# Pool's early residual-weight schedule before the expert loop, and the PE warm-up matmul counts around routing

A Trainium2 kernel in raw Bass, reviewed for correctness before it was run.

## The reference

~~~python
import numpy as np
import jax
import jax.numpy as jnp
def _softmax(x, axis=-1):
    return jax.nn.softmax(x, axis=axis)
def _gelu(x):
    return jax.nn.gelu(x, approximate=True)
def _silu(x):
    return jax.nn.silu(x)
def _sigmoid(x):
    return jax.nn.sigmoid(x)
def _layernorm(x, axis=-1, eps=1e-05):
    m = jnp.mean(x, axis=axis, keepdims=True)
    v = jnp.var(x, axis=axis, keepdims=True)
    return (x - m) / jnp.sqrt(v + eps)
def _scatter_add(tgt, idx, src, axis=0):
    return tgt.at[idx].add(src)
def _segment_sum(src, seg, n):
    return jax.ops.segment_sum(src, seg, n)
kernel_name = 'mk_flamingo_gated_d1_seqx_r4_bbd7c3'
def setup_inputs(seed: int=0):
    np.random.seed(seed)
    _w = jnp.asarray
    def _rec_inputs():
        import jax
        import jax.numpy as jnp
        _rk = jax.random.key(seed)
        x = 7.22e-05 + 1 * jax.random.normal(jax.random.fold_in(_rk, 1), (8, 256, 256), jnp.float32)
        _lenS = 256 - jax.random.randint(jax.random.fold_in(_rk, 7), (8,), 0, max(1, 256 // 4) + 1, jnp.int32)
        _lenS2 = 120 - jax.random.randint(jax.random.fold_in(_rk, 8), (8,), 0, max(1, 120 // 4) + 1, jnp.int32)
        _ctx_1024P = jax.random.normal(jax.random.fold_in(_rk, 11), (8, 16, 256), jnp.float32)
        _ctx_1024c = jax.random.dirichlet(jax.random.fold_in(_rk, 511), 0.3 * jnp.ones((16,), jnp.float32), (8, 120))
        _ctx_1024t = jnp.einsum('bsk,bkd->bsd', _ctx_1024c, _ctx_1024P)
        _ctx_1024t = _ctx_1024t * jax.lax.rsqrt(jnp.mean(jnp.square(_ctx_1024t)) + 1e-12) * 0.953939
        ctx_1024 = -1.52775e-05 + 0.999936 * (_ctx_1024t + 0.3 * jax.random.normal(jax.random.fold_in(_rk, 611), (8, 120, 256), jnp.float32))
        _g = jax.random.normal(jax.random.fold_in(_rk, 9001), (2, 1), jnp.float32)
        _g = jnp.sign(_g) * jnp.maximum(jnp.abs(_g), 1.0) + (_g == 0) * 1.0
        g_xattn = _g[0]
        g_ffn = _g[1]
        return (x, ctx_1024, g_xattn, g_ffn)
    x, ctx_1024, g_xattn, g_ffn = _rec_inputs()
    def _L0_xattn_setup():
        import jax, jax.numpy as jnp
        import numpy as np
        HIDDEN = 256
        key = jax.random.key(seed)
        ks = jax.random.split(key, 8)
        s = 1.0 / np.sqrt(HIDDEN)
        return {'query': jax.random.normal(ks[0], (8, 256, HIDDEN), dtype=jnp.float32), 'ref': jax.random.normal(ks[1], (8, 1024, HIDDEN), dtype=jnp.float32), 'Wq': jax.random.normal(ks[2], (HIDDEN, HIDDEN), dtype=jnp.float32) * s, 'bq': jax.random.normal(ks[3], (HIDDEN,), dtype=jnp.float32) * s, 'Wk': jax.random.normal(ks[4], (HIDDEN, HIDDEN), dtype=jnp.float32) * s, 'bk': jax.random.normal(ks[5], (HIDDEN,), dtype=jnp.float32) * s, 'Wv': jax.random.normal(ks[6], (HIDDEN, HIDDEN), dtype=jnp.float32) * s, 'bv': jax.random.normal(ks[7], (HIDDEN,), dtype=jnp.float32) * s}
    _L0_xattn_all = _L0_xattn_setup()
    _L0_xattn_in = {k: v for k, v in _L0_xattn_all.items() if k in ('Wq', 'bq', 'Wk', 'bk', 'Wv', 'bv')}
    del _L0_xattn_all
    def _L0_ffn_setup():
        import jax, jax.numpy as jnp
        import numpy as np
        S, B, H, I, E = (128, 2, 256, 704, 8)
        key = jax.random.key(seed)
        ks = jax.random.split(key, 5)
        return {'hidden_states': jax.random.normal(ks[0], (S, B, H), dtype=jnp.float32), 'router_w': jax.random.normal(ks[1], (E, H), dtype=jnp.float32) * 0.02, 'gate_w': jax.random.normal(ks[2], (E, I, H), dtype=jnp.float32) * 0.02, 'up_w': jax.random.normal(ks[3], (E, I, H), dtype=jnp.float32) * 0.02, 'down_w': jax.random.normal(ks[4], (E, H, I), dtype=jnp.float32) * 0.02}
    _L0_ffn_all = _L0_ffn_setup()
    _L0_ffn_in = {k: v for k, v in _L0_ffn_all.items() if k in ('router_w', 'gate_w', 'up_w', 'down_w')}
    del _L0_ffn_all
    return {'x': x, 'ctx_1024': ctx_1024, 'g_xattn': g_xattn, 'g_ffn': g_ffn, 'L0_xattn_Wq': _L0_xattn_in['Wq'], 'L0_xattn_bq': _L0_xattn_in['bq'], 'L0_xattn_Wk': _L0_xattn_in['Wk'], 'L0_xattn_bk': _L0_xattn_in['bk'], 'L0_xattn_Wv': _L0_xattn_in['Wv'], 'L0_xattn_bv': _L0_xattn_in['bv'], 'L0_ffn_router_w': _L0_ffn_in['router_w'], 'L0_ffn_gate_w': _L0_ffn_in['gate_w'], 'L0_ffn_up_w': _L0_ffn_in['up_w'], 'L0_ffn_down_w': _L0_ffn_in['down_w']}
def reference(x, ctx_1024, g_xattn, g_ffn, L0_xattn_Wq, L0_xattn_bq, L0_xattn_Wk, L0_xattn_bk, L0_xattn_Wv, L0_xattn_bv, L0_ffn_router_w, L0_ffn_gate_w, L0_ffn_up_w, L0_ffn_down_w):
    import jax
    import jax.numpy as jnp
    def _L0_xattn_ref(query, ref, Wq, bq, Wk, bk, Wv, bv):
        import jax, jax.numpy as jnp
        import numpy as np
        HIDDEN = 256
        norm_fact = 1.0 / np.sqrt(HIDDEN).astype(np.float32)
        Q = query @ Wq + bq
        K = ref @ Wk + bk
        V = ref @ Wv + bv
        scores = jnp.einsum('bqh,bkh->bqk', Q, K)
        attn = jax.nn.softmax(scores, axis=-1) * norm_fact
        return jnp.einsum('bqk,bkh->bqh', attn, V)
    def _L0_ffn_ref(hidden_states, router_w, gate_w, up_w, down_w):
        import jax, jax.numpy as jnp
        import numpy as np
        S, B, H, I, E = (128, 2, 256, 704, 8)
        router_logits = jnp.einsum('sbh,eh->sbe', hidden_states, router_w)
        routing_indices = jnp.argmax(router_logits, axis=-1)
        out = jnp.zeros_like(hidden_states)
        for e in range(E):
            mask = (routing_indices == e)[..., None]
            xe = jnp.where(mask, hidden_states, 0.0)
            g = jnp.einsum('sbh,ih->sbi', xe, gate_w[e])
            u = jnp.einsum('sbh,ih->sbi', xe, up_w[e])
            ye = jnp.einsum('sbi,hi->sbh', jax.nn.silu(g) * u, down_w[e])
            out = out + jnp.where(mask, ye, 0.0)
        return out
    x = x + jnp.tanh(g_xattn[0]) * _L0_xattn_ref(_layernorm(x, axis=-1), ctx_1024, L0_xattn_Wq, L0_xattn_bq, L0_xattn_Wk, L0_xattn_bk, L0_xattn_Wv, L0_xattn_bv)
    x = x + jnp.tanh(g_ffn[0]) * _L0_ffn_ref(_layernorm(x, axis=-1), L0_ffn_router_w, L0_ffn_gate_w, L0_ffn_up_w, L0_ffn_down_w)
    return x
_drawn_inputs = setup_inputs
def setup_inputs(seed=0):
    import zlib
    import numpy as np
    out = dict(_drawn_inputs(seed))
    spreads = {}
    factors = {'L0_xattn_bq': 7.236, 'L0_xattn_bk': 8.0, 'L0_xattn_bv': 8.0}
    for name, (base, spread) in spreads.items():
        noise = np.random.default_rng([zlib.crc32(name.encode()), seed]).standard_normal(out[name].shape)
        drawn = base * np.exp(spread * noise) if base else spread * noise
        out[name] = jnp.asarray(drawn.astype(out[name].dtype))
    for name, factor in factors.items():
        out[name] = (out[name] * factor).astype(out[name].dtype)
    return out
~~~

## The kernel before

This version passed the check below.

Parts that the change does not touch are left out, as marked.

~~~python
from contextlib import ExitStack
import concourse.bass as bass
from concourse import mybir
F32 = mybir.dt.float32
F32R = mybir.dt.float32r
BF16 = mybir.dt.bfloat16
I32 = mybir.dt.int32
U32 = mybir.dt.uint32
ALU = mybir.AluOpType
ACT = mybir.ActivationFunctionType
AX_X = mybir.AxisListType.X
P = 128
B, S, H = 8, 256, 256
K = 120
N = B * S
E, I = 8, 704
C = H // P
TB = S // P
KB = K + 1
W = H + E
SLOTS = 4
HAND_GU, HAND_D = 1, 2
NTOK = N // P
CI = (I + P - 1) // P
LAST = I - (CI - 1) * P
HALF = I // 2
GU = C * 2 * I
SIDE = I + LAST
ROW = SIDE + I
SPLIT = 3
THIRD = 4
RAW = 2
G = 336
BL = (G + P - 1) // P
BLOCK = tuple(min(P, G - P * k) for k in range(BL))
SIZES = (2 * P, 2 * P + 16, G)
FULL = BL - 1
MORE = (N - 1) // G
NP = E + MORE
NT = E * BL
NX = MORE * BL
SEATS = 5
AHEAD = 2
ORDER = (CI - 1,) + tuple(range(CI - 1))
PARTS = 2 * (CI - 1) + 1
EPS = 1e-5
MAGIC = 0x5F3759DF
NORM = H ** -0.5
def flamingo_moe(nc, x, ctxT, g_x, g_f, WqT, WkT, Wv, bv, WrT, Wgu, Wd, WdL, out):
    with ExitStack() as stack:
        def sb(name, shape, dt=F32):
            return stack.enter_context(nc.sbuf_tensor(name, shape, dt))
        def sem(name):
            return stack.enter_context(nc.semaphore(name))
        rows = nc.dram_tensor("x1_rows", (N + 1, H), F32, kind="Internal").ap()
# ... lines 56 to 77 left out
        MT = sb("MT", [P, C, H])
        negc = sb("negc", [P, C])
        wqbk = sb("wqbk", [P, C])
        A = sb("A", [P, C, B, K + E])
# ... lines 82 to 103 left out
        with ExitStack() as early:
            def sb_early(name, shape):
                return early.enter_context(nc.sbuf_tensor(name, shape, F32))
# ... lines 107 to 204 left out
        ps = stack.enter_context(nc.psum_tensor("ps", [P, 8, 512], F32))
# ... lines 206 to 296 left out
        REST = slice(FULL * P, G)
        TURNED = ps[:, 6, 0:C * FULL * P].rearrange("p (c t) -> p c t", c=C)
# ... lines 299 to 319 left out
        ALL = slice(0, NTOK)
        OWN = 3
        FIRST, HERE = slice(0, 2 * TB), slice(2 * TB, TB * (OWN + 1))
        AWAY = slice(TB * (OWN + 1), NTOK)
        A_BANK = (0, 1, 4, 5)
# ... lines 325 to 376 left out
                sp.wait_ge(a_hg, j - RAW + 1 - HAND_GU)
                e = sp.value_load(expert_x[0:1, j - E:j - E + 1], min_val=0, max_val=E - 1)
                one = bass.ds(e, 1)
                load_gu(j, Wgu[one].rearrange("o p n -> (o p) n"))
                load_d(j, Wd[one].rearrange("o p n -> (o p) n"), WdL[one].rearrange("o p n -> (o p) n"))
            surplus(sp, "sp", run)
            def sent(r):
                def both_of(first):
                    third(sp, "sp", sizes[r + SEATS], lambda: sp.wait_ge(d_scat[r], 16 * (first + BL)),
                          lambda: sp.wait_ge(d_scat[r], 16 * (first + FULL)))
                if r + SEATS < E:
                    third(sp, "sp", sizes[r], lambda: both_of(BL), lambda: both_of(FULL))
                else:
                    third(sp, "sp", sizes[r], lambda: sp.wait_ge(d_scat[r], 16 * BL),
                          lambda: sp.wait_ge(d_scat[r], 16 * FULL))
            for r in (3, 4, 0, 1, 2):
                sent(r)
        @block.gpsimd
        def _(pool):
            kinds = [
                lambda: pool.memset(ident[:], 0.0),
                lambda: pool.memset(tri[:], 1.0),
                lambda: pool.memset(ones_b[:], 1.0),
                lambda: pool.memset(xn[:, :, :, H - 1:H], 1.0),
                lambda: pool.memset(mean_w, 1.0 / H),
            ]
            for make in kinds:
                make().then_inc(k_pool, 1)
            fl = dict(allow_small_or_imprecise_dtypes=True)
            pool.wait_ge(k_pool, 5)
            pool.affine_select(out=ident[:], in_=ident[:], compare_op=ALU.not_equal, fill=1.0, base=0,
                               pattern=[[-1, P]], channel_multiplier=1).then_inc(k_pool, 1)
            pool.affine_select(out=tri[:], in_=tri[:], compare_op=ALU.is_gt, fill=0.0, base=0,
                               pattern=[[1, P]], channel_multiplier=-1).then_inc(k_pool, 1)
            pool.iota(iota_p[:], pattern=[[0, 1]], base=0, channel_multiplier=1, **fl).then_inc(k_pool, 1)
            pool.iota(iota_lo[:], pattern=[[1, P]], base=0, channel_multiplier=0, **fl).then_inc(k_pool, 1)
            pool.iota(iota_w[:].rearrange("p a b -> p (a b)"), pattern=[[-1, E]], base=E, channel_multiplier=0, **fl).then_inc(k_pool, 1)
            pool.iota(iota_t[:].rearrange("p a b -> p (a b)"), pattern=[[1, NTOK]], base=-NTOK, channel_multiplier=0, **fl).then_inc(k_pool, 1)
            pool.iota(bounds[:].rearrange("p a b -> p (a b)"), pattern=[[G, MORE]], base=G, channel_multiplier=0, **fl).then_inc(k_pool, 1)
            def low_gu_chunk(j, c, pieces):
                if j >= HAND_GU:
                    pool.wait_ge(a_hg, j + 1 - HAND_GU)
                raw, hi, lo = raw_of(j, c), halves(j, 0, c), halves(j, 1, c)
                for n in range(pieces):
                    where = (slice(None), n // 2, n % 2) if pieces > 1 else slice(None)
                    pool.tensor_tensor(lo[where], raw[where], hi[where].bitcast(F32), ALU.subtract)
                if c == C - 1:
                    pool.tensor_tensor(tails(j, 1), raw_tails(j), tails(j, 0).bitcast(F32), ALU.subtract).then_inc(p_lg, 1)
            def low_gu(j, pieces):
                for c in range(C):
                    low_gu_chunk(j, c, pieces)
            def low_d(j, pieces):
                if j >= HAND_D:
                    pool.wait_ge(a_hd, j + 1 - HAND_D)
                raw = raw_d[:, room_d(j)]
                for c in range(0, CI, CI // pieces):
                    some = slice(c, c + CI // pieces)
                    ins = pool.tensor_tensor(wd[:, j % SPLIT, some, 1, :], raw[:, some, :],
                                             wd[:, j % SPLIT, some, 0, :].bitcast(F32), ALU.subtract)
                ins.then_inc(p_ld, 1)
            linked = [0]
            def link(ins):
                linked[0] += 1
                ins.then_inc(p_chain, 1)
                pool.wait_ge(p_chain, linked[0])
            pool.wait_ge(d_bv, 16)
            pool.wait_ge(a_tg, 2)
            pool.wait_ge(a_u, 2)
            pool.tensor_scalar(V[96:P], bvb[96:P].unsqueeze(1).to_broadcast([P - 96, SLOTS, W]), tgn[96:P, 0:1], None,
                               ALU.mult).then_inc(p_vb, 1)
            pool.wait_ge(p_vb, 1)
            pool.wait_ge(v_guess1, 1)
            newton(pool, link, mv1[:, AWAY, 0], rs1[:, AWAY], nm1[:, AWAY], AWAY).then_inc(p_st1, 1)
            def own_d(e):
                pool.wait_ge(d_d[e], 48)
                link(pool.tensor_copy(wd[:, e % SPLIT, :, 0, :], raw_d[:, room_d(e)]))
                low_d(e, 3)
            def own_gu(e):
                pool.wait_ge(d_gu[e], 16)
                for c in range(C):
                    pool.tensor_copy(halves(e, 0, c), raw_of(e, c))
                link(pool.tensor_copy(tails(e, 0), raw_tails(e)))
                low_gu(e, 4)
            own_d(0)
            own_gu(0)
            own_d(1)
            pool.wait_ge(t_a, 4)
            pool.iota(iota_hi.rearrange("p (e k) t -> p e k t", e=E), pattern=[[NTOK, E], [1, BL], [0, NTOK]], base=0, channel_multiplier=0, **fl).then_inc(k_pool, 1)
            for par in range(2):
                pool.wait_ge(d_row[par], 16 * (B // 2))
            pool.wait_ge(d_zrow, 16)
            pool.wait_ge(v_tab, 1)
            def fetch(j, k, signal):
                pool.indirect_dma_start(
                    out=seat(j, k), out_offset=None, in_=rows,
                    in_offset=bass.IndirectOffsetOnAxis(ap=index(j, k), axis=0)).then_inc(signal, 16)
            def send(j, k, signal):
                if k < FULL:
                    pool.wait_ge(v_out, FULL * j + k + 1)
                else:
                    pool.wait_ge(v_out3, j + 1)
                pool.indirect_dma_start(
                    out=out, out_offset=bass.IndirectOffsetOnAxis(ap=index(j, k), axis=0),
                    in_=seat(j, k), in_offset=None, bounds_check=N - 1,
                    oob_is_err=False).then_inc(signal, 16)
            def sent(r):
                def both_of(first):
                    third(pool, "pool", sizes[r + SEATS], lambda: pool.wait_ge(d_scat[r], 16 * (first + BL)),
                          lambda: pool.wait_ge(d_scat[r], 16 * (first + FULL)))
                if r + SEATS < E:
                    third(pool, "pool", sizes[r], lambda: both_of(BL), lambda: both_of(FULL))
                else:
                    third(pool, "pool", sizes[r], lambda: pool.wait_ge(d_scat[r], 16 * BL),
                          lambda: pool.wait_ge(d_scat[r], 16 * FULL))
            def gather_full(j):
                r = j % SEATS
                if j >= SEATS:
                    third(pool, "pool", sizes[j - SEATS], lambda: pool.wait_ge(d_scat[r], 16 * BL),
                          lambda: pool.wait_ge(d_scat[r], 16 * FULL))
                for k in range(FULL):
                    fetch(j, k, d_gath[r][k])
            def gather_rest(j):
                if j == 0:
                    pool.wait_ge(v_used, 1)
                sizes.append(count(pool, j))
                third(pool, "pool", sizes[j], lambda: fetch(j, FULL, d_rest[j % SEATS]))
            def scatter_full(j):
                for k in range(FULL):
                    send(j, k, d_scat[j % SEATS])
            def scatter_rest(j):
                third(pool, "pool", sizes[j], lambda: send(j, FULL, d_scat[j % SEATS]))
            sizes = []
            for j in range(AHEAD):
                gather_full(j)
                gather_rest(j)
            low_gu(1, 1)
            low_gu_chunk(SPLIT - 1, 0, 1)
            low_gu_chunk(SPLIT - 1, 1, 1)
            gather_full(AHEAD)
            low_d(SPLIT - 1, 1)
            gather_rest(AHEAD)
            for j in range(1, E - AHEAD):
                gather_full(j + AHEAD)
                low_gu_chunk(j + AHEAD, 0, 1)
                scatter_full(j - 1)
                low_gu_chunk(j + AHEAD, 1, 1)
                gather_rest(j + AHEAD)
                scatter_rest(j - 1)
                low_d(j + AHEAD, 1)
            for j in range(E - AHEAD - 1, E):
                scatter_full(j)
                scatter_rest(j)
            def run(j):
                if j == E:
                    pool.wait_ge(p_lg, E)
                    pool.iota(iota_x[:].rearrange("p (e k) t -> p e k t", e=MORE), pattern=[[NTOK, MORE], [1, BL], [0, NTOK]], base=0, channel_multiplier=0, **fl)
                    pool.iota(iota_k[:].rearrange("p a b -> p (a b)"), pattern=[[1, MORE]], base=0, channel_multiplier=0, **fl).then_inc(p_more, 1)
                    pool.wait_ge(v_where, 1)
                    for r in range(SEATS):
                        sent(r)
                if j >= E + SEATS:
                    pool.wait_ge(d_more_out, 16 * BL * (j - SEATS - E + 1))
                for k in range(BL):
                    fetch(j, k, d_more_in)
                low_gu(j, 1)
                low_d(j, 1)
                for k in range(BL):
                    send(j, k, d_more_out)
            surplus(pool, "pool", run)
        @block.scalar
        def _(act):
            rv = rows[0:N].rearrange("(b t p) h -> b p t h", p=P, t=TB)
            for c in range(C):
                act.dma_start(wqT[:, c, :], WqT[P * c:P * c + P, :]).then_inc(d_wq[c], 16)
            act.dma_start(xin[:, TB:2 * TB, :], x[1].rearrange("(t p) h -> p t h", p=P)).then_inc(d_x[1], 16)
            cv = ctxT.rearrange("(c p) n -> p c n", c=C)
            for n in range(2):
                act.dma_start(ctx_sb[:, :, 480 * n:480 * n + 480], cv[:, :, 480 * n:480 * n + 480]).then_inc(d_ctx[n], 16)
            act.dma_start(gates[0:1, 0:1], g_x).then_inc(d_g, 16)
            act.dma_start(gates[0:1, 1:2], g_f).then_inc(d_g, 16)
            act.dma_start(bvb[:, 0:H], bv.to_broadcast([P, H])).then_inc(d_bv, 16)
            for m in range(C):
                act.wait_ge(t_mt, m + 1)
                act.activation(negc[:, m:m + 1], ps[:, 4 + m, H - 1:H], ACT.Copy, scale=-1.0).then_inc(a_neg, 1)
                act.activation(MT[:, m, H - 1:H], ps[:, 4 + m, H:H + 1], ACT.Copy)
                act.wait_ge(a_neg, m + 1)
                act.activation(MT[:, m, 0:H - 1], ps[:, 4 + m, 0:H - 1], ACT.Identity,
                               bias=negc[:, m:m + 1]).then_inc(a_mt, 1)
            def norm1(i):
                if i <= OWN:
                    act.wait_ge(v_st1, 1 if i < 2 else 2)
                else:
                    act.wait_ge(p_st1, 1)
                if i >= 2:
                    act.wait_ge(t_t1, i - 1)
                for k in range(TB):
                    t = TB * i + k
                    ins = act.activation(xn[:, i % 2, k, 0:H - 1], xin[:, t, 0:H - 1], ACT.Identity,
                                         scale=rs1[:, t:t + 1], bias=nm1[:, t:t + 1])
                ins.then_inc(a_xn, 1)
            def scored(q):
                n, m = q // 2, q % 2
                act.wait_ge(t_a, q + 1)
                act.activation(A[:, m, 4 * n:4 * n + 4, 0:K], ps[:, A_BANK[q], 0:480].rearrange("p (b k) -> p b k", k=K), ACT.Identity,
                               scale=-1.0, bias=wqbk[:, m:m + 1]).then_inc(a_a, 1)
            def turned1(i):
                act.wait_ge(t_t1, i + 1)
                if i:
                    act.wait_ge(t_s, i)
                act.activation(xnT[:].rearrange("p c s -> p (c s)"), ps[:, 0, :], ACT.Copy).then_inc(a_xnT, 1)
            def exps(i):
                act.wait_ge(v_max, i + 1)
                if i >= 2:
                    act.wait_ge(t_t2, i - 1)
                    act.wait_ge(v_x1, i - 1)
                for k in range(TB):
                    t, at = TB * i + k, TB * (i % 2) + k
                    ins = act.activation(prob[:, at, 0:K], scores_of(i)[:, k, 0:K], ACT.Exp, scale=-1.0,
                                         bias=negmax[:, t:t + 1], accum_out=prob[:, at, K:KB])
                ins.then_inc(a_exp, 1)
            def turned2(i):
                act.wait_ge(t_t2, i + 1)
                if i:
                    act.wait_ge(t_pv, i)
                act.activation(pT[:], ps[0:KB, 3, 0:S], ACT.Copy).then_inc(a_pT, 1)
            def turned_wv(c):
                act.wait_ge(t_wvt, c + 1)
                act.activation(wvT[:, c, 0:H], ps[:, 2 + c, 0:H], ACT.Copy).then_inc(a_wvt, 1)
            def turned_bv():
                act.wait_ge(t_wvt, C + 1)
                act.activation(wvT[:, :, H:H + P], ps[:, 3, 0:C * P].rearrange("p (c n) -> p c n", c=C), ACT.Copy).then_inc(a_wvt, 1)
            def high(src, dst):
                return act.activation(dst, src, ACT.Copy)
            def high_gu(j, part, parts):
                c = part * C // parts
                some = slice(None) if parts == C else slice(part % 2, part % 2 + 1)
                high(raw_of(j, c)[:, some], halves(j, 0, c)[:, some])
                if part == parts - 1:
                    high(raw_tails(j), tails(j, 0)).then_inc(a_hg, 1)
            def high_d(j, part, parts):
                size = CI // parts
                some = slice(size * part, size * (part + 1))
                last = high(raw_d[:, room_d(j), some, :], wd[:, j % SPLIT, some, 0, :])
                if part == parts - 1:
                    last.then_inc(a_hd, 1)
            def split_first_gu(e):
                act.wait_ge(d_gu[e], 16)
                for part in range(2):
                    high_gu(e, part, 2)
            act.wait_ge(t_wqbk, 1)
            act.activation(wqbk[:], ps[:, 6, 0:C], ACT.Copy, scale=-1.0).then_inc(a_wqbk, 1)
            for c in range(C):
                turned_wv(c)
            norm1(0)
            act.wait_ge(a_wqbk, 1)
            scored(0)
            scored(1)
            turned1(0)
            norm1(1)
            act.wait_ge(t_tg, 1)
            act.activation(tg[:], ps[:, 7, 0:2], ACT.Tanh, scale=float(H)).then_inc(a_tg, 1)
            act.wait_ge(a_tg, 1)
            act.activation(tgn[:], tg[:, 0:1], ACT.Copy, scale=NORM).then_inc(a_tg, 1)
            turned_bv()
            exps(0)
            turned1(1)
            act.wait_ge(t_u, 1)
            act.activation(wv[:, :, H:W], ps[:, 7, 16:16 + C * E].rearrange("p (c e) -> p c e", c=C), ACT.Copy).then_inc(a_u, 1)
            scored(2)
            norm1(2)
            act.wait_ge(t_u, 2)
# ... lines 648 to 785 left out
        def _(pe):
# ... lines 787 to 800 left out
                    if q == 0:
                        pe.wait_ge(a_mt, c + 1)
                    last = pe.matmul(ps[:, A_BANK[q], 0:480], MT[:, c, P * m:P * m + P], ctx_sb[:, c, 480 * n:480 * n + 480],
                                     start=(c == 0), stop=(c == C - 1))
                last.then_inc(t_a, 1)
            def router_mean():
                pe.wait_ge(d_wr, 32)
                pe.wait_ge(k_pool, 5)
                pe.wait_ge(a_wqbk, 1)
                for c in range(C):
                    last = pe.matmul(ps[:, 6, 8:8 + E], mean_w, wrT[:, c, :], start=(c == 0), stop=(c == C - 1))
                last.then_inc(t_wr, 1)
            def turn_wv():
                pe.wait_ge(d_wv, 16)
                pe.wait_ge(k_pool, 6)
                for c in range(C):
                    for m in range(C):
                        last = pe.transpose(ps[:, 2 + c, P * m:P * m + P], wv[:, m, P * c:P * c + P], ident[:])
                    last.then_inc(t_wvt, 1)
            def turn_bv():
                pe.wait_ge(d_bv, 16)
                pe.wait_ge(a_wvt, C)
                for c in range(C):
                    last = pe.transpose(ps[:, 3, P * c:P * c + P], bvb[:, P * c:P * c + P], ident[:])
                last.then_inc(t_wvt, 1)
            def router_values(m):
                if m == 0:
                    pe.wait_ge(v_wrc, 1)
                    pe.wait_ge(a_wvt, C)
                    pe.wait_ge(a_tg, 1)
                elif m == C:
                    pe.wait_ge(a_wvt, C + 1)
                    pe.wait_ge(a_u, 1)
                for c in range(C):
                    last = pe.matmul(ps[:, 7, 16 + E * m:16 + E * m + E], wvT[:, c, P * m:P * m + P], wrc[:, c, :],
                                     start=(c == 0), stop=(c == C - 1))
                if m:
                    last.then_inc(t_u, 1)
            def turn1(i):
                pe.wait_ge(a_xn, i + 1)
                if i:
                    pe.wait_ge(a_xnT, i)
                for k in range(TB):
                    for c in range(C):
                        last = pe.transpose(ps[:, 0, S * c + P * k:S * c + P * k + P],
                                            xn[:, i % 2, k, P * c:P * c + P], ident[:])
                last.then_inc(t_t1, 1)
            def context(i):
                if i:
                    pe.wait_ge(v_v, i)
                else:
                    pe.wait_ge(a_u, 1)
                    pe.wait_ge(v_wrc, 1)
                for c in range(C):
                    last = pe.matmul(ps[0:K, 6, 0:W], ctx_sb[:, c, K * i:K * i + K], wv[:, c, :],
                                     start=(c == 0), stop=(c == C - 1))
                last.then_inc(t_v, 1)
            def scores(i):
                pe.wait_ge(a_xnT, i + 1)
                if i == 0:
                    pe.wait_ge(a_wvt, 1)
                    pe.wait_ge(v_ax, 1)
                elif i == 1:
                    pe.wait_ge(a_u, 2)
                else:
                    pe.wait_ge(a_exp, i - 1)
                for k in range(TB):
                    for c in range(C):
                        last = pe.matmul(scores_of(i)[:, k, :], xnT[:, c, P * k:P * k + P],
                                         A[:, c, i, :], start=(c == 0), stop=(c == C - 1))
                last.then_inc(t_s, 1)
            def turn2(i):
                pe.wait_ge(a_exp, i + 1)
                if i:
                    pe.wait_ge(a_pT, i)
                else:
                    pe.wait_ge(a_wvt, C + 1)
                for k in range(TB):
                    last = pe.transpose(ps[0:KB, 3, P * k:P * k + P], prob[:, TB * (i % 2) + k, :], ident[:])
                last.then_inc(t_t2, 1)
            def values(i):
                pe.wait_ge(a_pT, i + 1)
                pe.wait_ge(v_v, i + 1)
                if i:
                    pe.wait_ge(v_vr, i)
                else:
                    pe.wait_ge(a_a, 4)
                for k in range(TB):
                    last = pe.matmul(ps[:, 4 + k, 0:W], pT[:, P * k:P * k + P], V[0:KB, i % SLOTS, :],
                                     start=True, stop=True)
                last.then_inc(t_pv, 1)
            def query_bias():
                pe.wait_ge(v_wqx, 2)
                for m in range(C):
                    for c in range(C):
                        last = pe.matmul(ps[:, 6, m:m + 1], wqx[:, c, P * m:P * m + P], wkT[:, c, H:H + 1],
                                         start=(c == 0), stop=(c == C - 1))
                last.then_inc(t_wqbk, 1)
            def spread_gates():
                pe.wait_ge(d_g, 32)
                pe.wait_ge(k_pool, 5)
                pe.matmul(ps[:, 7, 0:2], mean_w[0:1, :], gates[0:1, :], start=True, stop=True).then_inc(t_tg, 1)
            query_bias()
            for _ in range(5):
                pe.matmul(ps[:, 7, 0:2 * H], quiet[:, 0:P], quiet[:], start=True, stop=True)
            turn_wv()
            score_weights(0)
            score_weights(1)
            router_mean()
            pe.wait_ge(k_pool, 12)
            pe.wait_ge(a_a, 1)
            turn1(0)
            spread_gates()
            pe.wait_ge(a_a, 2)
            scores(0)
            turn_bv()
            turn1(1)
            for m in range(C):
                router_values(m)
            score_weights(2)
            router_values(C)
            score_weights(3)
            context(0)
            for i in range(B):
                turn2(i)
                if i + 1 < B:
                    scores(i + 1)
                if i + 2 < B:
                    turn1(i + 2)
                values(i)
                if i + 1 < B:
                    context(i + 1)
            def spin(n):
                for _ in range(n):
                    pe.matmul(ps[:, 1, 0:P], ones_b[:], tri[:], start=True, stop=True)
            spin(28)
            pe.wait_ge(v_sort, 1)
            pe.matmul(ps[:, 0, 0:(NTOK + 1) * E], tri[:], oh[:].rearrange("p t e -> p (t e)"), start=True, stop=False,
                      skip_group_check=True)
            for t in range(NTOK):
                last = pe.matmul(ps[:, 0, E * (t + 1):E * (NTOK + 1)].rearrange("p (t e) -> p t e", e=E), ones_b[:],
                                 oh[:, t:t + 1, :].to_broadcast([P, NTOK - t, E]), start=False, stop=(t == NTOK - 1),
                                 skip_group_check=True)
            last.then_inc(t_rk, 1)
            spin(52)
            pe.wait_ge(v_lo, 1)
            pe.wait_ge(a_lo, 1)
            for t in range(NTOK):
                last = pe.matmul(ps[:, 2, 0:2 * NT], ohlo[:, t, :], uv[:, :, :, t].rearrange("p a n -> p (a n)"),
                                 start=(t == 0), stop=(t == NTOK - 1))
            last.then_inc(t_tab, 1)
            pe.wait_ge(v_used, 1)
            sizes = [count(pe, 0), count(pe, 1)]
            spin(110)
            def turn_x(j, n_tokens):
                if j:
                    pe.wait_ge(v_xhT, j)
                for k in range(FULL):
                    pe.wait_ge(a_xh, FULL * j + k + 1)
                    for c in range(C):
                        last = pe.transpose(TURNED[:, c, P * k:P * k + P], xh[:, k, P * c:P * c + P], ident[:])
                last.then_inc(t_tx, 1)
                def turn_rest():
                    if j > 1:
                        pe.wait_ge(v_out3, j - 1)
                    if j:
                        pe.wait_ge(v_xhT3, j)
                    pe.wait_ge(a_xh3, j + 1)
                    size = BLOCK[FULL]
                    for c in range(C):
                        last = pe.transpose(TURNED3[:, c, :], xh[0:size, FULL, P * c:P * c + P], ident[0:size, 0:size])
                    last.then_inc(t_tx3, 1)
                third(pe, "pe", n_tokens, turn_rest, lambda: pe.sem_inc(t_tx3, 1))
            PASSES = [(0, 0), (0, 1), (1, 0)]
            def product(j, i, kind, bank, n):
                for c in range(C):
                    for w_part, x_part in PASSES:
                        last = pe.matmul(ps[:, bank, 0:n], weights(j, w_part, c, i, kind), xhT[:, j % 2, x_part, c, 0:n],
                                         start=(c == 0 and (w_part, x_part) == PASSES[0]),
                                         stop=(c == C - 1 and (w_part, x_part) == PASSES[-1]))
                return last
            def up(j, s, n):
                q = CI * j + s
                i = chunk(q)
                if s == 0 and n > SIZES[0]:
                    pe.wait_ge(v_xhT3, j + 1)
                if q >= 2:
                    pe.wait_ge(a_sg, q - 1)
                if i < CI - 1:
                    product(j, i, 0, gate_bank(q), n).then_inc(t_gu, 1)
                    if q >= 3:
                        pe.wait_ge(v_hT, q - 2)
                    product(j, i, 1, up_bank(q), n).then_inc(t_gu, 1)
                else:
                    if q >= 3:
                        pe.wait_ge(v_hT, q - 2)
                    product(j, i, 0, up_bank(q), n).then_inc(t_gu, 2)
            def down(j, n_tokens):
                pe.wait_ge(p_ld, j + 1)
                if j:
                    pe.wait_ge(v_out, FULL * j)
                    pe.wait_ge(v_out3, j)
                def add(k, s):
                    i = ORDER[s]
                    some = slice(P * k, P * k + BLOCK[k])
                    pairs = [(2 * i, 0), (2 * i, 1), (2 * i + 1, 0)] if i < CI - 1 else [(2 * i, 0), (2 * i, 1)]
                    for n, (h_part, w_part) in enumerate(pairs):
                        last = pe.matmul(y_of(j, k), hT[:, h_part, some], wd[:, j % SPLIT, i, w_part, :],
                                         start=(s == 0 and n == 0 and (k % 2 == 0 or j == E - 1)), stop=(s == CI - 1 and n == len(pairs) - 1),
                                         skip_group_check=True)
                    return last
                for k in range(FULL):
                    for s in range(CI - 1):
                        if k == 0:
                            pe.wait_ge(v_hT, CI * j + s + 1)
                        add(k, s)
                    if j == E - 1:
                        pe.wait_ge(v_hT, CI * j + CI)
                        add(k, CI - 1).then_inc(t_y, 1)
                if j != E - 1:
                    pe.wait_ge(v_hT, CI * j + CI)
                    for k in range(FULL):
                        add(k, CI - 1).then_inc(t_y, 1)
                def last_block():
                    if j + 1 < E:
                        pe.wait_ge(v_xhT3, j + 2)
                    for s in range(CI):
                        last = add(FULL, s)
                    last.then_inc(t_y3, 1)
                third(pe, "pe", n_tokens, last_block, lambda: pe.sem_inc(t_y3, 1))
            turn_x(0, sizes[0])
            for j in range(E):
                pe.wait_ge(p_lg, j + 1)
                pe.wait_ge(v_xhT, j + 1)
                for s in range(CI):
                    sized(pe, "pe", sizes[j], lambda n: up(j, s, n))
                sizes.append(count(pe, j + 2))
                if j + 1 < E:
                    turn_x(j + 1, sizes[j + 1])
                down(j, sizes[j])
            def run(j):
                if j == E:
                    pe.wait_ge(v_more, 1)
                    for t in range(NTOK):
                        last = pe.matmul(ps[:, 2, 0:2 * NX], ohlo_x[:, t, :], uv_x[:, :, :, t].rearrange("p a n -> p (a n)"),
                                         start=(t == 0), stop=(t == NTOK - 1))
                    last.then_inc(t_more, 1)
                    pe.wait_ge(v_where, 1)
                turn_x(j, None)
                pe.wait_ge(p_lg, j + 1)
                pe.wait_ge(v_xhT, j + 1)
                for s in range(CI):
                    up(j, s, G)
                down(j, None)
            surplus(pe, "pe", run)
        @block.vector
        def _(dve):
            chained = [0]
            def link(ins):
                chained[0] += 1
                ins.then_inc(v_chain, 1)
                dve.wait_ge(v_chain, chained[0])
            def measured(lo, hi):
                for b in range(lo, hi):
                    dve.wait_ge(d_x[b], 16)
                    for k in range(TB):
                        ins = dve.bn_stats(st1[:, TB * b + k, :], xin[:, TB * b + k, :])
                return ins
            def moments(t):
                for n in range(t.start, t.stop):
                    ins = dve.bn_aggr(mv1[:, n, :], st1[:, n, :])
                return ins
            def scales(t, chain):
                link(guess(dve, link, mv1[:, t, 1], t))
                newton_fused(dve, chain, mv1[:, t, 0], rs1[:, t], nm1[:, t], t).then_inc(v_st1, 1)
            dve.memset(quiet, 1.0).then_inc(v_quiet, 1)
            dve.wait_ge(d_wq[0], 32)
            dve.wait_ge(d_wq[1], 32)
            dve.tensor_tensor(wqx[:, :, 0:H - 1], wqT[:, :, 0:H - 1], wqT[:, :, H - 1:H].to_broadcast([P, C, H - 1]),
                              ALU.subtract).then_inc(v_wqx, 1)
            dve.tensor_copy(wqx[:, :, H - 1:H], wqT[:, :, H:H + 1]).then_inc(v_wqx, 1)
            link(measured(0, 2))
            link(moments(FIRST))
            scales(FIRST, link)
            def context(i):
                dve.wait_ge(t_v, i + 1)
                dve.tensor_scalar(V[0:K, i % SLOTS, :], ps[0:K, 6, 0:W], tgn[0:K, 0:1], None, ALU.mult).then_inc(v_v, 1)
            def minima(i):
                dve.wait_ge(t_s, i + 1)
# ... lines 1090 to 1157 left out
            EARLY, LATE = slice(0, NTOK - TB), slice(NTOK - TB, NTOK)
# ... lines 1159 to 1337 left out
def kernel(x, ctx_1024, g_xattn, g_ffn, L0_xattn_Wq, L0_xattn_bq, L0_xattn_Wk, L0_xattn_bk, L0_xattn_Wv,
# ... lines 1339 to 1361 left out
    args = [nc.dram_tensor(k, a.shape, mybir.dt.from_np(a.dtype), kind="ExternalInput").ap() for k, a in arrays.items()]
    out = nc.dram_tensor("out", (N, H), F32, kind="ExternalOutput").ap()
# ... lines 1364 to 1367 left out
~~~

## The change

The change shortens the Pool queue between the first gathers and the expert loop, so that expert 2's residual gate/up weights and the third gather are issued sooner. It also lengthens the three runs of dummy matmuls that fill PE's waits for the sort, the table lookups and the first expert's gathered tokens. Those longer runs are meant to keep the PE clock warm until the first expert's real matmuls start.

~~~diff
--- before.py
+++ after.py
@@ -508,9 +508,8 @@
             sizes = []
             for j in range(AHEAD):
                 gather_full(j)
                 gather_rest(j)
-            low_gu(1, 1)
             low_gu_chunk(SPLIT - 1, 0, 1)
             low_gu_chunk(SPLIT - 1, 1, 1)
             gather_full(AHEAD)
             low_d(SPLIT - 1, 1)
@@ -932,27 +931,27 @@
                     context(i + 1)
             def spin(n):
                 for _ in range(n):
                     pe.matmul(ps[:, 1, 0:P], ones_b[:], tri[:], start=True, stop=True)
-            spin(28)
+            spin(54)
             pe.wait_ge(v_sort, 1)
             pe.matmul(ps[:, 0, 0:(NTOK + 1) * E], tri[:], oh[:].rearrange("p t e -> p (t e)"), start=True, stop=False,
                       skip_group_check=True)
             for t in range(NTOK):
                 last = pe.matmul(ps[:, 0, E * (t + 1):E * (NTOK + 1)].rearrange("p (t e) -> p t e", e=E), ones_b[:],
                                  oh[:, t:t + 1, :].to_broadcast([P, NTOK - t, E]), start=False, stop=(t == NTOK - 1),
                                  skip_group_check=True)
             last.then_inc(t_rk, 1)
-            spin(52)
+            spin(104)
             pe.wait_ge(v_lo, 1)
             pe.wait_ge(a_lo, 1)
             for t in range(NTOK):
                 last = pe.matmul(ps[:, 2, 0:2 * NT], ohlo[:, t, :], uv[:, :, :, t].rearrange("p a n -> p (a n)"),
                                  start=(t == 0), stop=(t == NTOK - 1))
             last.then_inc(t_tab, 1)
             pe.wait_ge(v_used, 1)
             sizes = [count(pe, 0), count(pe, 1)]
-            spin(110)
+            spin(140)
             def turn_x(j, n_tokens):
                 if j:
                     pe.wait_ge(v_xhT, j)
                 for k in range(FULL):
~~~

## The check

The check is the build for the chip, then a run in the instruction-level simulator with its race detector on. The run must end, and the outputs must be finite and agree with the reference within bounds. The ways it can end:

A. it passes
B. a data race: two accesses to the same memory (SBUF, PSUM or DRAM) that nothing orders, a PSUM bank conflict among them
C. a semaphore race: a wait that different increments can meet, or an increment or clear that is not ordered with a wait and can change what the wait sees
D. deadlock or hang: instructions wait on each other for ever, whether the build finds the cycle, the simulator stops, or the run times out
E. NaN or inf turns up in an output or on the way
F. wrong values: finite, but they differ from the reference by more than the check allows
G. a read of memory that was never written or still holds another tile's data, or an access out of bounds
H. the build refuses the kernel: no space, an operand or instruction that the hardware rules do not allow, or a check of the builder such as low-precision accumulation
I. the chip stops the program with an error

## The review, before the run

**Count of `p_lg`, the semaphore the removed line fed.** `low_gu_chunk` increments `p_lg` once per expert, when `c == C - 1`. Before the change:
- `own_gu(0)` gave 1 and `low_gu(1, 1)` gave 2.
- `low_gu_chunk(SPLIT - 1, 1, 1)`, for expert 2, gave 3.
- The loop `for j in range(1, E - AHEAD)` has trips 1 to 5, for experts 3 to 7, and brought the total to 8 = E.

After the change the total is 7. The diff adds no replacement increment on any engine. The surplus code's `pool.wait_ge(p_lg, E)` confirms that the intended total was exactly E.

**Who waits on it.** PE runs `pe.wait_ge(p_lg, j + 1)` for every j in `range(E)`.
- j = 0 passes on `own_gu(0)`.
- j = 1 needs 2, which now arrives with expert 2's low half.
- j = k for k from 2 to 6 needs k + 1, which arrives with expert k + 1's low half in Pool trip k - 1. That sits behind `scatter_full(k - 2)`, which needs only expert k - 2's output, so progress continues.
- j = 7 needs 8, and no increment is left.

PE stops there, so expert 7's `t_gu` and `t_y` never come. `v_out` never reaches 15, so Pool stops in `scatter_full(7)`. Only `low_gu(j, 1)` in the surplus could raise `p_lg` again, and Pool reaches it only after that scatter. If the surplus were entered, Pool would also wait on itself there for a count of 8. This is an unsatisfiable wait that does not depend on timing.

**Data behind the same line.** For expert 1, ACT writes `halves(1, 0, c)`. `low_gu(1, 1)` was the visible writer of `halves(1, 1, c)` and `tails(1, 1)`. `PASSES` contains `(1, 0)`, so `product(1, ...)` still uses `weights(1, 1, ...)` as an operand.

With SPLIT = 3, room 1's low half is first written for expert 4. PE therefore multiplies bytes never written as weights. If nothing else has used them they are NaN in the simulator. This read comes earlier in simulated time than the hang, so a simulator that stops at a NaN operand would report that first. If `quiet`, `mean_w` or an early tensor shares those bytes, the values would be finite garbage. The allocations are not shown.

**Room reuse.** `low_gu_chunk(j)` waits `a_hg >= j + 1 - HAND_GU`. The high half of the same room must already wait for PE to leave it, so expert 4's write should stay ordered after PE's expert-1 reads. For experts 2 to 6, PE's wait is now met one expert late. That is stricter than needed and opens no new race. Raw buffers have RAW = 2 rooms. If the hidden `load_gu` gates on `p_lg >= j - 1`, it only loses overlap. Removing expert 1's low pass also removes a reader of raw room 1.

**Single writer of `p_lg`.** All visible increments come from Pool in program order, so there is no ambiguity between sources for a semaphore race.

**Spins.** `spin(54)`, `spin(104)` and `spin(140)` write `ps[:, 1, 0:P]` from `ones_b` and `tri`, both set long before. They start at the same program points as the old spins. Before the first one, PE has passed `a_exp` for all eight batches, so the score reads are finished. Later uses of bank 1 begin with PE writes queued in order behind the spins. Each spin is a complete `start=True, stop=True` group. More of them only adds time.

**Other counts.**
- `p_ld` is untouched: `own_d(0)`, `own_d(1)`, `low_d(2)` and five in the loop give 8.
- `a_hg` keeps its producer, and expert 2's `a_hg >= 2` wait is unchanged.
- Gather and scatter counts, shapes and dtypes are unchanged, so a build refusal is unlikely.

**Least trusted place:** the missing `low_gu(1, 1)`. It loses both the eighth `p_lg` increment and expert 1's residual weights. The hang is certain from visible code if the run gets that far. The open question is whether the unwritten operand is reported first.

Chances: A 1%, B 2%, C 1%, D 52%, E 22%, G 18%, F 3%, H 0.5%, I 0.5%.

Forecast: D

## The result

The version read memory that it had not written, or went out of bounds.

~~~text
RuntimeError: Attempt to read data for sbuf tensor wgu (id: 8) accessed memory that's uninitialized
~~~

## The repair

A later version passed the same check. Against the failing version:

~~~diff
--- before.py
+++ after.py
@@ -456,18 +456,19 @@
                 for c in range(C):
                     pool.tensor_copy(halves(e, 0, c), raw_of(e, c))
                 link(pool.tensor_copy(tails(e, 0), raw_tails(e)))
                 low_gu(e, 4)
             own_d(0)
             own_gu(0)
             own_d(1)
             pool.wait_ge(t_a, 4)
             pool.iota(iota_hi.rearrange("p (e k) t -> p e k t", e=E), pattern=[[NTOK, E], [1, BL], [0, NTOK]], base=0, channel_multiplier=0, **fl).then_inc(k_pool, 1)
+            low_gu(1, 1)
             for par in range(2):
                 pool.wait_ge(d_row[par], 16 * (B // 2))
             pool.wait_ge(d_zrow, 16)
             pool.wait_ge(v_tab, 1)
             def fetch(j, k, signal):
                 pool.indirect_dma_start(
                     out=seat(j, k), out_offset=None, in_=rows,
                     in_offset=bass.IndirectOffsetOnAxis(ap=index(j, k), axis=0)).then_inc(signal, 16)
             def send(j, k, signal):
~~~

## Why

**The fault.** The change deleted `low_gu(1, 1)` from Pool and put nothing in its place. That call did two jobs. It wrote expert 1's residual gate/up weights, `halves(1, 1, c)` and `tails(1, 1)`, and it gave `p_lg` its second increment through `if c == C - 1`.

**Why the wait did not stop PE.** PE guards each expert with `pe.wait_ge(p_lg, j + 1)`. The semaphore counts finished residual passes and does not say which expert finished.
- `own_gu(0)` raises `p_lg` to 1.
- With the deletion, the next raise comes from `low_gu_chunk(SPLIT - 1, 1, 1)`. SPLIT is 3, so this is expert 2, and `p_lg` becomes 2.
- For j = 1, PE needs 2. Expert 2's increment meets that wait.

**The read.** `PASSES = [(0, 0), (0, 1), (1, 0)]`, so every product of expert 1 takes `weights(1, 1, c, i, kind)` as an operand in its third pass. ACT writes the high half of expert 1 (`high_gu`), and the low half had no writer left.

The definitions of `halves` and `weights` are omitted. The `j % SPLIT` indexing of `wd` suggests that the rooms rotate by three. On that reading, the next expert to fill room 1's low half is expert 4, which comes later. The simulator then reports `sbuf tensor wgu (id: 8) accessed memory that's uninitialized`. The name fits the gate/up weight tensor.

**What would have followed.** The printed increments of `p_lg` ahead of the surplus code now total 7: one from expert 0, one from expert 2, and five from the loop for experts 3 to 7. PE's wait at j = 7 asks for 8. That wait could not be met, but the run ended at the read, so the hang was not run.

**The repair.** Its single added line is `low_gu(1, 1)`. It stands after the `iota_hi` instruction and before the `d_row` waits, so it is earlier than its original place after the first gathers.
- It restores the writer of expert 1's low half.
- It restores the increment order. `p_lg` reaches 2 only after expert 1's residual, 3 after expert 2's, and 8 after expert 7's.
- Inside it, `pool.wait_ge(a_hg, j + 1 - HAND_GU)` asks for 1 when j = 1, so Pool still subtracts ACT's finished high half.

This cures the cause: the bytes get their true contents, and the wait again means what PE takes it to mean. The later hang goes with it. The new place also keeps this pass out of the stretch between the first gathers and expert 2's residual, which is the stretch the change shortened.

**What had no part in it.** The three longer runs, `spin(54)`, `spin(104)` and `spin(140)`, are not touched by the repair, and the repaired version passes. They write only `ps[:, 1, 0:P]` and read neither `wgu` nor `p_lg`.

**What is not settled.** The message names neither the instruction nor the expert. That the reader was PE at expert 1 rests on the code, and on the one-line repair being enough.

## On a chip

Yes. By the code, PE would multiply whatever bytes lay in that part of `wgu` as expert 1's residual weights and could give wrong rows for that expert; it would then wait for a `p_lg` of 8, while the printed increments ahead of the surplus code stop at 7 and Pool waits for expert 7's output before it gets to the surplus. The Trainium skill's page "Debugging Trainium Hangs" lists unsatisfiable semaphore waits as a cause of kernel hangs; neither effect was run on a chip.

## The review in hindsight

The review named the cause exactly: the missing `low_gu(1, 1)`, its lost increment, and the operand left unwritten for the `(1, 0)` pass. It still forecast D, at 52% against 18% for G.

The step that went wrong is the ranking at the end: "The hang is certain from visible code if the run gets that far. The open question is whether the unwritten operand is reported first." The certainty of the later event was allowed to outweigh the earlier one. The review's own arithmetic had already placed them. PE passes j = 1 because expert 2 brings `p_lg` to 2, and reads the low half there, while the unmet wait is at j = 7.

It also left open that the bytes might hold finite garbage from `quiet`, `mean_w` or an early tensor. The allocations were left out, so the printed code could not settle that; the message shows that at least some of the bytes read had never been written. It put more weight on E, 22%, than on G, although an operand with no writer is itself a read of unwritten memory; in this run the simulator reported that read.

## What to carry to other kernels

When a producer call is removed or moved, list both what it wrote and what it signalled, and find who now does each. A counting semaphore shared by several producers in turn can have its threshold met by the next producer, so check that count n still means item n is ready, as well as checking the final total. When one edit causes two failures, place both on the consumer's own program order: here the unwritten operand of expert 1 came before the missing count at expert 7.
